# A change to a kernel

A Trainium2 kernel in raw Bass. Each change is traced through the code before it is run; then its result is given, and at the end why.

## The inputs

From the reference program:

~~~python
kernel_name = 'mk_seq_postln_d1_jaxref_r4_fa05a4'
~~~

The reference program's inputs, by name, type and shape:

~~~text
L0_attn_x: float32 [8, 1024, 256]
L0_attn_Wq: float32 [256, 256]
L0_attn_bq: float32 [256]
L0_attn_Wk: float32 [256, 256]
L0_attn_bk: float32 [256]
L0_attn_Wv: float32 [256, 256]
L0_attn_bv: float32 [256]
L0_attn_Wo: float32 [256, 256]
L0_attn_bo: float32 [256]
L0_ffn_router_w0: float32 [256, 32]
L0_ffn_wg0: float32 [32, 256, 128]
L0_ffn_wu0: float32 [32, 256, 128]
L0_ffn_wd0: float32 [32, 128, 256]
L0_ffn_router_w1: float32 [256, 32]
L0_ffn_wg1: float32 [32, 256, 128]
L0_ffn_wu1: float32 [32, 256, 128]
L0_ffn_wd1: float32 [32, 128, 256]
~~~

## The kernel

This version passes the check below. Parts that the changes do not touch are left out, as marked.

~~~python
import numpy as np
import concourse.bass as bass
from concourse import mybir
from contextlib import ExitStack
F32, BF16, I32, U32 = mybir.dt.float32, mybir.dt.bfloat16, mybir.dt.int32, mybir.dt.uint32
F32R = mybir.dt.float32r
ALU, ACT, AX = mybir.AluOpType, mybir.ActivationFunctionType, mybir.AxisListType
P = 128
L, D, H, DH = 1024, 256, 16, 16
DC = D // P
G = 4
HALF = 512
KC = L // P
UPB = H // G
STEPS = (L // HALF) * KC
SPB = UPB * STEPS
LEAD = STEPS + 10
NPART, NTERM = 2, 3
Q_RUNS, K_RUNS = ((0, 0, 1), (1, 0, 2)), ((0, 0, 2), (2, 0, 1))
ROWS = NTERM * DH
XROWS = ROWS + NPART
# ... lines 22 to 27 stand in the diff
PV_LAG = 2
TOP12 = -4096
EPS = 1e-5
NE, HID, NG, TOPK = 32, 128, 2, 2
RSQRT_SEED = 0x5F3759DF
def n_tiles(tokens):
# ... lines 34 to 41 left out
def schedule(nb):
    b_jobs, a_jobs = {}, {}
    put = lambda jobs, t, *job: jobs.setdefault(t, []).append(job)
    for b in range(nb):
        start, end = SPB * b, SPB * (b + 1)
        for u in range(UPB):
            put(b_jobs, start + STEPS * u - 7, "M", UPB * b + u)
# ... lines 49 to 55 left out
        for i in range(KC // 2):
            put(b_jobs, end + 48 + i, "T", b, i)
            put(a_jobs, end + 50 + i, "L", b, i)
# ... lines 59 to 61 left out
ROW = D + 1
NSET = 4
# ... lines 64 to 66 left out
QUARTER = L // QUARTERS
HEADS = (0, 2, 1, 3)
MAX_STEPS, NORM_STEPS, TOP_STEPS, ROUTE_STEPS, RANK_STEPS = 2, 2 * KC + 13, 2 * KC * NG + 2, 8, 11
SPLIT_STEPS = 8
SPILL_STEPS = 5
def home(nb):
    return nb * L - 2 * P
# ... lines 74 to 77 left out
def scatter_rows(pool, source, g, kk, index, dram):
    return pool.indirect_dma_start(dram["rows"][g], bass.IndirectOffsetOnAxis(ap=index, axis=0), source, None)
def attention_phase(nc, nb, dram, keep, cols):
# ... lines 81 to 101 left out
    with ExitStack() as ctx:
        sb = lambda name, shape, dt=F32: ctx.enter_context(nc.sbuf_tensor(name + "_sb", shape, dt))
        ps = lambda name, shape: ctx.enter_context(nc.psum_tensor(name, shape, F32))
        sem = lambda name: ctx.enter_context(nc.semaphore(name))
        x_t = sb("x_t", [P, DC, L])
        w_q, w_k, w_v, w_o = (sb(n, [P, DC, D]) for n in ("w_q", "w_k", "w_v", "w_o"))
        bias = sb("bias", [P, 3, DC])
        bo_row = sb("bo_row", [P, D])
        trig = sb("trig", [P, 2, L])
# ... lines 111 to 117 stand in the diff
        k_stack = [sb(f"k_stack{i}", [P, PAIRS_U, L]) for i in range(NSTK)]
        v_sb = [sb(f"v_sb{i}", [P, KC * H * VW + DH]) for i in range(2)]
        probs = [sb(f"probs{i}", [P, G, HALF]) for i in range(NPR)]
        maxima = [sb(f"maxima{i}", [P, 2, PAIRS_U * KC]) for i in range(2)]
        max_parts = sb("max_parts", [P, 2, NPART, PAIRS_U * KC])
        max_rows = sb("max_rows", [G * KC * NPART, P])
        o_raw = sb("o_raw", [P, 2, HALF])
        o_feat = [sb(f"o_feat{i}", [P, DC, L]) for i in range(2)]
        o_den = sb("o_den", [P, DC, L])
# ... lines 127 to 132 stand in the diff
        rstd, half_var, newton, shift = (sb(n, [P, KC]) for n in ("rstd", "half_var", "newton", "shift"))
        logits = sb("logits", [P, KC * NG, NE])
        top_val = sb("top_val", [P, KC * NG, 8])
        top_idx = sb("top_idx", [P, KC * NG, 8], U32)
        shifted = sb("shifted", [P, KC * NG * NE + KC * NG])
# ... lines 138 to 146 left out
        s_par, s_xt, s_y = sem("parameters_in"), sem("x_t_in"), sem("y_in")
        s_set, s_ones = sem("constants_made"), sem("ones_made")
        s_bfill, s_bdrain = sem("b_filled"), sem("b_drained")
        s_afill, s_adrain = sem("a_filled"), sem("a_drained")
        s_pv, s_ocp = sem("pv_done"), sem("o_copied")
        s_den = sem("den_moved")
        s_oraw = sem("o_raw_out")
        s_swap, s_parts = sem("swapped_in"), sem("parts_out")
        s_pool, s_mask = sem("pool_step"), sem("upper_parts_made")
        s_stack = [sem(f"stack_in{i}") for i in range(NSTK)]
        s_mrow = sem("max_rows_in")
        s_max, s_recip, s_norm = sem("max_parts_made"), sem("reciprocals_made"), sem("norm_step")
        s_scaled = sem("rows_scaled")
        s_top, s_route, s_rank = sem("top2_step"), sem("route_step"), sem("rank_step")
        s_x1 = sem("x1_out")
        s_eexp = sem("router_exp")
        s_blank, s_spill = sem("blank_out"), sem("spill_step")
        s_stage, s_marked = [sem(f"stage_in{i}") for i in range(2)], sem("stage_marked")
        s_list = keep["s_list"]
        block = ctx.enter_context(nc.Block())
        consts = keep["consts"]
        con = lambda name: consts[:, cols[name][0]:cols[name][0] + cols[name][1]]
        pool_no = {}
        k_step = lambda b, c: SPB * b + (-48, -16)[c]
        pool_order = []
        for b in range(nb):
            for c in range(DC):
                pool_order.append((k_step(b, c), "split", (b, c)))
            pool_order.append((SPB * b + 57, "bias_y", (b,)))
            pool_order.append((SPB * (b + 1) + 8, "norm_o", (b,)))
            pool_order.append((SPB * (b + 1) + 69, "choose", (b,)))
            pool_order.append((SPB * (b + 1) + 78, "rank_sums", (b,)))
            if b < nb - 1:
                for t in range(KC):
                    pool_order.append((SPB * (b + 2) + 27 + 4 * t, "list", (b, t)))
        pool_order.sort(key=lambda x: x[0])
        count = 0
        for _, name, args in pool_order:
            pool_no[(name, args)] = count
# ... lines 186 to 206 stand in the diff
            n = b * DC + c
            vec.wait_ge(s_pool, pool_no[("split", (b, c))] + 3 * (which + 1))
            if which == 0 and c == 1 and b >= 2:
# ... lines 210 to 215 stand in the diff
            at = pool_no[("norm_o", (b,))]
            eng.wait_ge(s_oraw, 16 * (G + 1) * UPB * (b + 1))
            eng.wait_ge(s_den, 16 * (2 + H) * (b + 1))
            for c in range(DC):
                o = o_feat[b % 2][:, c, :]
                eng.tensor_tensor(o, o, o_den[:, c, :], ALU.mult).then_inc(s_pool, 1)
                eng.wait_ge(s_pool, at + 2 * c + 1)
                eng.tensor_scalar(o, o, bias[:, 2, c:c + 1], None, ALU.add).then_inc(s_pool, 1)
        def choose(pool, b):
# ... lines 225 to 232 left out
            pool.tensor_scalar(keep["weight"][:, 0, :, tile], by(denom[:, :]), 0.5, None, ALU.mult).then_inc(s_route, 1)
# ... lines 234 to 236 left out
            pool.tensor_tensor(keep["weight"][:, 1, :, tile], by(exps[:, n * NE:]),
                               keep["weight"][:, 0, :, tile], ALU.mult).then_inc(s_route, 1)
        def rank_sums(pool, b):
# ... lines 240 to 246 left out
            pool.tensor_tensor(get(totals[:, :]), get(totals[:, :]),
                              keep["count"][:, :, :].unsqueeze(3).to_broadcast([P, NG, NE, KC]), ALU.add).then_inc(s_rank, 1)
            pool.wait_ge(s_rank, at + 4)
            pool.tensor_tensor(keep["count"][:, :, :], keep["count"][:, :, :],
                              get(incl[:, :])[:, :, :, KC - 1], ALU.add).then_inc(s_rank, 1)
            pool.wait_ge(s_rank, at + 5)
            pool.tensor_tensor(rr, rr, get(totals[:, :]).rearrange("p g e t -> p g t e"), ALU.add).then_inc(s_rank, 1)
            if b == nb - 1:
# ... lines 255 to 259 left out
                pool.tensor_tensor(far, far, keep["spill"][:, :, :].unsqueeze(2).to_broadcast([P, NG, KC, NE]),
                                   ALU.mult).then_inc(s_rank, 1)
                pool.wait_ge(s_rank, at + 8)
                pool.tensor_tensor(rr, rr, far, ALU.add).then_inc(s_rank, 1)
                at += 3
            pool.wait_ge(s_rank, at + 6)
# ... lines 266 to 290 stand in the diff
                sp.wait_ge(s_parts, 16 * 2 * (b * DC + c + 1))
                if u >= NSTK:
                    sp.wait_ge(s_bfill, b_no[("S", STEPS * (u - NSTK + 1) - 1, HEADS[-1])] + 1)
                sp.wait_ge(s_ones, 2 * NSTK)
                for stk, which, runs in ((q_stack, 0, Q_RUNS), (k_stack, 1, K_RUNS)):
                    src = dram["parts"][b * DC + c, which].rearrange("t (r j) l -> (t r) j l", j=2 * G)
                    for side in range(2):
                        head = (g % 2) * G + side
                        for term, part, n in runs:
                            lo = side * SIDE + term * DH
                            sp.dma_start(stk[u % NSTK][lo:lo + n * DH, :, :],
                                         src[part * DH:(part + n) * DH, head:head + G - 1:2, :]
                                         ).then_inc(s_stack[u % NSTK], 16)
            def max_row(u):
                sp.wait_ge(s_bdrain, b_no[("M", u)] + 1)
                n = PAIRS_U * KC
                for side in range(2):
                    for part in range(NPART):
                        row = side * SIDE + ROWS + part
                        lo = (side * NPART + part) * n
                        sp.dma_start(q_stack[u % NSTK][row:row + 1, :, :].rearrange("o j (t q) -> o (j t) q", q=P),
                                     max_rows[lo:lo + n, :]).then_inc(s_mrow, 16)
            def o_out(u):
# ... lines 314 to 317 left out
                for j in range(G):
                    lo = (g % 2) * G * DH + j * DH
                    sp.dma_start(o_feat[b % 2][lo:lo + DH, g // 2, :].rearrange("p (a l) -> p a l", a=2),
                                 o_raw[32 * j:32 * j + DH, :, :]).then_inc(s_oraw, 16)
                sp.dma_start(dram["den"][b, g * G:(g + 1) * G, :].rearrange("h (a l) -> h a l", a=2),
                             o_raw[DH:P:32, :, :]).then_inc(s_oraw, 16)
            def den_in(b):
                sp.wait_ge(s_oraw, 16 * (G + 1) * UPB * (b + 1))
# ... lines 326 to 328 left out
                sp.dma_start(den[:, :], dram["den"][b].rearrange("h (a l) -> (h a) l", a=P // H)).then_inc(s_den, 16)
            def den_out(b):
                sp.wait_ge(s_recip, b + 1)
                sp.dma_start(dram["inv"][b].rearrange("h (a l) -> (h a) l", a=P // H), den[:, :]).then_inc(s_den, 16)
                if b:
                    sp.wait_ge(s_pool, norm_o_done(b - 1))
                sp.wait_ge(s_den, 16 * ((2 + H) * b + 2))
                for h in range(H):
                    lo = h % (P // DH) * DH
                    sp.dma_start(o_den[lo:lo + DH, h * DH // P, :],
                                 dram["inv"][b, h:h + 1, :].to_broadcast([DH, L])).then_inc(s_den, 16)
            def blank(i):
                g, at = divmod(i * BLANK, NE)
                rows = dram["rows"][g][0:NE * region(nb), :].rearrange("(e r) w -> r e w", e=NE)
                if i == 0:
                    sp.wait_ge(s_ones, 2 * NSTK + 4)
                if at == 0:
                    spill = dram["rows"][g][NE * region(nb):, :].rearrange("(e r) w -> r e w", e=2)
                    sp.dma_start(spill[0:P], keep["blank"][:, :].unsqueeze(1).to_broadcast([P, 2, ROW])).then_inc(s_blank, 16)
                sp.dma_start(rows[0:P, at:at + BLANK, :], keep["blank"][:, :].unsqueeze(1).to_broadcast([P, BLANK, ROW])
                             ).then_inc(s_blank, 16)
            def next_x(b):
                sp.wait_ge(s_bfill, max(b_no[("K", b - 1, 1, QUARTERS - 1)], b_no[("V", b - 1, KC - 1)]) + 1)
                sp.dma_start(x_t[:, :, :], dram["x_t"][b]).then_inc(s_xt, 16)
            def residual(b):
# ... lines 354 to 359 stand in the diff
                sp.dma_start(dram["x1"][b * L:(b + 1) * L, :].rearrange("(t p) d -> p t d", p=P),
                             y[:, :, :]).then_inc(s_x1, 16)
            def stage_in(b, t):
                m = b * KC + t
                sp.wait_ge(s_x1, 16 * (b + 1))
                if m >= 2:
                    sp.wait_ge(s_list[t % 2], 16 * LISTS * (m // 2))
                sp.dma_start(stage[t % 2][:, :, 0:D], dram["x1"][m * P:(m + 1) * P, :].unsqueeze(1).to_broadcast([P, TOPK, D])
                             ).then_inc(s_stage[t % 2], 16)
            turns = []
            for i in range(n_blank):
                turns.append(((i + 1) * (n_steps - 8) / (n_blank + 1) + 0.5, 9, blank, (i,)))
            for b in range(nb):
                for c in range(DC):
                    t = k_step(b, c)
                    turns.append((t + 1, 0, swap, (b, c, 0)))
                    turns.append((t + 3, 0, swap, (b, c, 1)))
                    turns.append((t + 13, 0, parts_out, (b, c, 0)))
# ... lines 378 to 384 stand in the diff
                turns.append((SPB * (b + 1) + 48, 5, x1_out, (b,)))
                if b + 1 < nb:
                    turns.append((SPB * b + 3, 6, next_x, (b + 1,)))
                    for t in range(KC):
                        turns.append((SPB * (b + 2) + 27 + LISTS * (t - 1.5), 7, stage_in, (b, t)))
            for u in range(n_units):
                turns.append((STEPS * u - 6, 2, max_row, (u,)))
                turns.append((STEPS * (u + 1) + 2, 3, o_out, (u,)))
            turns.sort(key=lambda x: (x[0], x[1]))
            for _, _, transfer, args in turns:
# ... lines 395 to 398 left out
        def _(pool):
            for i in range(NSTK):
                for n, lo in enumerate((SIDE // 2, SIDE + SIDE // 2)):
                    pool.memset(k_stack[i][lo:lo + SIDE // 2, :, :], -1.0).then_inc(s_ones, 1)
            pool.wait_ge(s_ones, 2 * NSTK)
            pool.memset(v_sb[0][:, :], 1.0).then_inc(s_ones, 1)
            pool.wait_ge(s_ones, 2 * NSTK + 1)
            pool.memset(v_sb[1][:, :], 1.0).then_inc(s_ones, 1)
            pool.wait_ge(s_ones, 2 * NSTK + 2)
            pool.memset(ones_bf[:, :], 1.0).then_inc(s_ones, 1)
# ... lines 409 to 415 stand in the diff
                elif name == "split":
                    rotate(pool, *args, 0)
                    rotate(pool, *args, 1)
                    lower(pool, *args, 0)
# ... lines 420 to 426 stand in the diff
                    norm_o(pool, *args)
                elif name == "choose":
                    choose(pool, *args)
                elif name == "rank_sums":
                    rank_sums(pool, *args)
                elif name == "list":
# ... lines 433 to 439 left out
                    pool.tensor_copy(rows[:, :, D:ROW].bitcast(I32), keep["place"][:, :, m:m + 1]).then_inc(s_marked, 1)
                    pool.wait_ge(s_marked, m + 1)
                    for n, (g, kk) in enumerate((g, kk) for g in range(NG) for kk in range(TOPK)):
                        pool.wait_ge(s_pv, min(SPB * (b + 2) + 26 + LISTS * t + n, n_steps))
                        scatter_rows(pool, rows[:, kk, :], g, kk, listed[:, kk, g, at:at + 1], dram).then_inc(s_list[t % 2], 16)
# ... lines 445 to 459 stand in the diff
            def values(b, i):
                src = arrived()
                if b >= 2:
                    act.wait_ge(s_pv, SPB * (b - 1))
                act.activation(v_sb[b % 2][:, i * H * VW:(i + 1) * H * VW].rearrange("p (h d) -> p h d", d=VW)[:, :, 0:DH],
                               src[:, 0:D].rearrange("p (h d) -> p h d", d=DH), ACT.Copy).then_inc(s_bdrain, 1)
            def columns(b, i):
                src = arrived()
                act.wait_ge(s_parts, 16 * 2 * min((b + 2) * DC + 1, nb * DC))
                if i == 0 and b == nb - 1:
                    act.wait_ge(s_afill, a_no[("L", b - 1, KC // 2 - 1)] + 1)
                act.activation(x1_t[:, 2 * i:2 * i + 2, :, :], src[:, :].rearrange("p (a b c) -> p a b c", a=2, b=DC),
                               ACT.Copy).then_inc(s_bdrain, 1)
            def maxima_rows(u):
                src = arrived()
                if u:
# ... lines 476 to 481 stand in the diff
                        if t >= NPR:
                            act.wait_ge(s_pv, t - NPR + 1)
                        act.activation(probs[t % NPR][:, j, :], src[:, :], ACT.Exp,
                                       scale=float(DH) ** -0.5).then_inc(s_bdrain, 1)
                n = t - PV_LAG
                if 0 <= n < n_steps and n % KC == KC - 1:
                    done = n // KC
                    act.wait_ge(s_pv, n + 1)
                    if done >= 2 and done % 2 == 0:
                        act.wait_ge(s_oraw, 16 * (G + 1) * (done // 2))
                    act.activation(o_raw[:, done % 2, :], ps_o[:, :], ACT.Copy).then_inc(s_ocp, 1)
                for name, *args in b_jobs.get(t, []):
                    if name in ("Q", "K"):
                        features("QK".index(name), *args)
                    elif name == "V":
                        values(*args)
                    elif name == "T":
# ... lines 499 to 501 left out
                for b in range(nb):
                    i = t - SPB * (b + 1) - 43
                    if 0 <= i < KC // 2:
                        act.wait_ge(s_norm, NORM_STEPS * (b + 1))
                        for a in (2 * i, 2 * i + 1):
                            act.activation(y[:, a, :], y[:, a, :], ACT.Identity, bias=shift[:, a:a + 1],
# ... lines 508 to 512 left out
        def _(pe):
# ... lines 514 to 519 left out
                return ps_b[n % NBR]
            def a_tile():
                n = a_next[0]
                a_next[0] += 1
                if n >= NAR:
                    pe.wait_ge(s_adrain, n - NAR + 1)
# ... lines 526 to 534 stand in the diff
                                    start=dc == 0, stop=dc == DC - 1)
# ... lines 536 to 541 stand in the diff
                ins.then_inc(s_bfill, 1)
            def columns(b, i):
                out = b_tile()
                pe.wait_ge(s_scaled, KC * (b + 1))
                for a in range(2):
                    for dc in range(DC):
                        at = (a * DC + dc) * P
                        ins = pe.transpose(out[:, at:at + P], y[:, 2 * i + a, dc * P:(dc + 1) * P], con("ident"))
# ... lines 550 to 555 stand in the diff
            def project_out(b, i):
                out = a_tile()
                pe.wait_ge(s_pool, norm_o_done(b))
                for c in range(DC):
                    ins = pe.matmul(out[:, 0, 0:D], o_feat[b % 2][:, c, i * P:(i + 1) * P], w_o[:, c, :],
                                    start=c == 0, stop=c == DC - 1)
                ins.then_inc(s_afill, 1)
            def route(b, i):
                out = a_tile()
                pe.wait_ge(s_bdrain, b_no[("T", b, i)] + 1)
                for a in range(2):
                    for dc in range(DC):
                        ins = pe.matmul(out[:, 0, a * NG * NE:(a + 1) * NG * NE], x1_t[:, 2 * i + a, dc, :], router[:, dc, :],
# ... lines 569 to 578 left out
            def score_t(t, j):
                u, s = divmod(t, STEPS)
                qh, kc = divmod(s, KC)
                lo, jj = j % 2 * SIDE, j // 2
                out = b_tile()
                if s == 0 and j == HEADS[0]:
                    pe.wait_ge(s_mrow, 16 * 2 * NPART * (u + 1))
                pe.matmul(out[:, :], k_stack[u % NSTK][lo:lo + XROWS, jj, kc * P:(kc + 1) * P].bitcast(F32R),
                          q_stack[u % NSTK][lo:lo + XROWS, jj, qh * HALF:(qh + 1) * HALF].bitcast(F32R),
                          start=True, stop=True).then_inc(s_bfill, 1)
# ... lines 589 to 595 stand in the diff
                                k_stack[u % NSTK][lo:lo + ROWS, jj, kh * HALF:(kh + 1) * HALF].bitcast(F32R),
                                start=True, stop=True)
                if kh == 1:
                    ins.then_inc(s_afill, 1)
            def pv(t):
                u, s = divmod(t, STEPS)
# ... lines 602 to 606 left out
                if kc == 0 and t:
                    pe.wait_ge(s_ocp, t // KC)
                v = v_sb[b % 2]
                for j in range(G):
                    at = (kc * H + g * G + j) * VW
# ... lines 612 to 620 stand in the diff
                    out = a_tile() if in_a else None
                    for kh in range(2):
                        if in_a:
                            score(ta, 1 - k, kh, out)
                        if in_b:
# ... lines 626 to 628 left out
                for name, *args in b_jobs.get(t, []):
                    if name in ("Q", "K"):
                        features("QK".index(name), *args)
                    elif name == "V":
                        values(*args)
                    elif name == "T":
# ... lines 635 to 637 left out
                for name, *args in a_jobs.get(t, []):
                    if name == "O":
                        project_out(*args)
                    elif name == "L":
# ... lines 642 to 645 left out
        def _(vec):
            filled = [0]
            def arrived():
# ... lines 649 to 651 left out
            def add_heads(b, i):
                src = arrived()
                vec.wait_ge(s_pool, pool_no[("bias_y", (b,))] + 1)
                vec.tensor_tensor(y[:, i, :], src[:, 0, 0:D], y[:, i, :], ALU.add).then_inc(s_adrain, 1)
            def take_logits(b, i):
                src = arrived()
                n = 2 * NG * NE
                vec.tensor_copy(logits[:, 2 * NG * i:2 * NG * (i + 1), :],
                                src[:, 0, 0:n].rearrange("p (a e) -> p a e", e=NE)).then_inc(s_adrain, 1)
            def take_counts(b):
                src = arrived()
                vec.tensor_copy(totals[:, :].rearrange("p (g e t) -> p g t e", g=NG, t=KC),
                                src[:, 0, :].rearrange("p (g t e) -> p g t e", g=NG, t=KC)).then_inc(s_rank, 1)
                vec.tensor_copy(rank_of[:, :], src[:, 1, :]).then_inc(s_adrain, 1)
            def split_max(u):
                vec.wait_ge(s_adrain, a_no[("A", STEPS * (u + 1) - 1)] + 2)
# ... lines 668 to 675 left out
            def split_upper(b, c, which):
                upper(vec, b, c, which)
# ... lines 678 to 682 left out
            def norm(b):
# ... lines 684 to 695 left out
                vec.scalar_tensor_tensor(shift[:, :], mean_var[:, :, 0], -1.0, rstd[:, :], ALU.mult, ALU.mult).then_inc(s_norm, 1)
                yield 1
            def top2(b):
                n = KC * NG
                at = TOP_STEPS * b
                vec.wait_ge(s_adrain, a_no[("L", b, KC // 2 - 1)] + 1)
# ... lines 702 to 713 left out
            def route(b):
# ... lines 715 to 717 left out
                vec.tensor_reduce(denom[:, :], exps[:, 0:n * NE].rearrange("p (a e) -> p a e", e=NE), AX.X, ALU.add).then_inc(s_route, 1)
# ... lines 719 to 731 left out
            def ranks(b):
# ... lines 733 to 735 left out
                vec.tensor_tensor_scan(incl[:, :], con("scan"), totals[:, :], 0.0, ALU.mult, ALU.add).then_inc(s_rank, 1)
                yield 6
            def spill():
# ... lines 739 to 741 left out
                vec.scalar_tensor_tensor(move[:, :, :], keep["count"][:, :, :], float(region(nb)), number, ALU.is_gt, ALU.mult).then_inc(s_spill, 1)
# ... lines 743 to 750 left out
                vec.tensor_scalar(move[:, :, :], move[:, :, :], float(SPILL), float((NE + 1) * region(nb) - home(nb)), ALU.mult, ALU.add).then_inc(s_spill, 1)
                yield 1
                vec.wait_ge(s_spill, 4)
                vec.scalar_tensor_tensor(move[:, :, :], number, float(-region(nb)), move[:, :, :], ALU.mult, ALU.add).then_inc(s_spill, 1)
                yield 1
            def ranks_of_choices(b):
# ... lines 757 to 761 left out
                vec.tensor_reduce(keep["rank"][:, 0, :, half], ii, AX.X, ALU.add).then_inc(s_rank, 1)
                yield 6
                vec.tensor_reduce(keep["rank"][:, 1, :, half], rr, AX.X, ALU.add).then_inc(s_rank, 1)
# ... lines 765 to 769 left out
                vec.scalar_tensor_tensor(listed[:, :, :, half], keep["expert"][:, :, :, half], float(region(nb)),
                                         keep["rank"][:, :, :, half], ALU.mult, ALU.add).then_inc(s_rank, 1)
                yield 1
            chores = [(STEPS * u - 10, 0, split_max(u)) for u in range(n_units)]
            for b in range(nb):
                for c in range(DC):
                    if b or c:
                        chores += [(k_step(b, c) + 8, 0, split_upper(b, c, 0)), (k_step(b, c) + 11, 0, split_upper(b, c, 1))]
# ... lines 778 to 780 left out
            chores.append((SPB * nb + 79, 5, spill()))
            def between(t):
                room = 4 if 0 <= t + LEAD < n_steps else 1 << 30
                while True:
                    ready = [x for x in chores if x[0] <= t and (room > 0 or x[1] == 0)]
                    if not ready:
                        break
                    chore = min(ready, key=lambda x: (x[1] != 0, x[0]))
                    cost = next(chore[2], None)
                    if cost is None:
# ... lines 791 to 797 stand in the diff
                                  ALU.mult, ALU.add).then_inc(s_set, 1)
            vec.tensor_copy(tri_bf[:, :], con("tri")).then_inc(s_set, 1)
            vec.wait_ge(s_set, NSET)
            for which in range(2):
                rotate(vec, 0, 0, which)
                upper(vec, 0, 0, which)
            for which in range(2):
                lower(vec, 0, 0, which)
            for t in range(first, steps_end):
                if t == n_steps + 7:
                    vec.wait_ge(s_pool, pool_no[("norm_o", (nb - 1,))])
                    norm_o(vec, nb - 1)
                ta = t + LEAD
                if 0 <= ta < n_steps:
                    u, i = divmod(ta, STEPS)
                    if i == 0 and u >= 2:
                        vec.wait_ge(s_max, MAX_STEPS * (u - 1))
                    for k in range(2):
                        src = arrived()
                        vec.tensor_reduce(maxima[u % 2][:, 1 - k, i:i + 1], src[:, :, :].rearrange("p a q -> p (a q)"), AX.X,
                                          ALU.max).then_inc(s_adrain, 1)
                between(t)
                for name, *args in a_jobs.get(t, []):
                    if name == "O":
                        add_heads(*args)
                    elif name == "L":
# ... lines 824 to 829 left out
def inverse_root(vec, s_done, at, var, rstd, half_var, scratch):
    vec.tensor_scalar(half_var[:, :], var, EPS, None, ALU.add).then_inc(s_done, 1)
# ... lines 832 to 836 left out
    vec.tensor_scalar(rstd[:, :].bitcast(I32), rstd[:, :].bitcast(I32), -1.0, float(RSQRT_SEED), ALU.mult, ALU.add).then_inc(s_done, 1)
    yield 1
    for i in range(3):
        vec.wait_ge(s_done, at + 3 + 3 * i)
        vec.tensor_tensor(scratch[:, :], rstd[:, :], rstd[:, :], ALU.mult).then_inc(s_done, 1)
        yield 1
        vec.wait_ge(s_done, at + 4 + 3 * i)
        vec.scalar_tensor_tensor(scratch[:, :], scratch[:, :], -0.5, half_var[:, :], ALU.mult, ALU.mult).then_inc(s_done, 1)
        yield 1
        vec.wait_ge(s_done, at + 5 + 3 * i)
        vec.scalar_tensor_tensor(rstd[:, :], scratch[:, :], 1.5, rstd[:, :], ALU.add, ALU.mult).then_inc(s_done, 1)
        yield 1
def tables(tiles):
    cols, width = const_layout(tiles)
    out = np.zeros((P, width), np.float32)
    trig = np.zeros((P, 2, L), np.float32)
    put = lambda name, v: out.__setitem__((slice(None), slice(cols[name][0], cols[name][0] + cols[name][1])), v)
    inv_freq = (np.float32(1.0) / np.float32(10000.0) ** (np.arange(0, DH, 2, dtype=np.float32) / np.float32(DH))).astype(np.float32)
    angle = (np.arange(L, dtype=np.float32)[:, None] * inv_freq[None, :]).astype(np.float32).T
    dim = np.arange(P) // (P // DH)
    trig[:, 0] = np.cos(angle)[dim % (DH // 2)]
    trig[:, 1] = (np.sin(angle)[dim % (DH // 2)] * np.where(dim < DH // 2, np.float32(-1), np.float32(1))[:, None])
# ... lines 859 to 864 left out
    return out, trig
def host_arrays(inp, nb):
    x = np.ascontiguousarray(inp["attn_x"][:nb])
    by_dim = np.arange(D).reshape(DC, P // DH, DH).transpose(0, 2, 1).reshape(D)
    chunks = lambda w: np.ascontiguousarray(w.reshape(DC, P, -1).transpose(1, 0, 2))
    out = {
        "x_t": np.ascontiguousarray(x.transpose(0, 2, 1).reshape(nb, DC, P, L).transpose(0, 2, 1, 3)),
        "x": np.ascontiguousarray(x.reshape(nb, KC, P, D).transpose(0, 2, 1, 3)),
        "w_q": chunks(inp["attn_Wq"].T[:, by_dim]),
        "w_k": chunks(inp["attn_Wk"].T[:, by_dim]),
        "w_v": chunks(inp["attn_Wv"].T),
        "w_o": chunks(inp["attn_Wo"].T),
        "bias": np.ascontiguousarray(np.stack([inp["attn_bq"][by_dim], inp["attn_bk"][by_dim], inp["attn_bv"]])
                                     .reshape(3, DC, P).transpose(2, 0, 1)),
        "bo_row": np.ascontiguousarray(np.broadcast_to(inp["attn_bo"][None, :], (P, D))),
        "router": chunks(np.concatenate([inp["ffn_router_w0"], inp["ffn_router_w1"]], axis=1)),
    }
    out["consts"], out["trig"] = tables(n_tiles(nb * L))
    by_chunk = lambda w: w.reshape(NE, DC, P, HID).transpose(2, 0, 1, 3)
    for g in range(NG):
        out[f"w_gu{g}"] = np.ascontiguousarray(np.stack([by_chunk(inp[f"ffn_wg{g}"]), by_chunk(inp[f"ffn_wu{g}"])], axis=3))
        out[f"w_d{g}"] = np.ascontiguousarray(inp[f"ffn_wd{g}"].transpose(1, 0, 2))
    return out
def expert_phase(nc, nb, dram, keep, cols):
    tokens = nb * L
    NT = n_tiles(tokens)
    TT = nb * KC
# ... lines 892 to 900 left out
    def backs_at(n):
        span = NT - BACK_FROM - ADD_LAG - 3
        part = lambda i: min(TT, max(0, i) * TT // span)
        return range(part(n - NT - BACK_FROM), part(n - NT - BACK_FROM + 1))
    with ExitStack() as ctx:
        sb = lambda name, shape, dt=F32: ctx.enter_context(nc.sbuf_tensor(name + "_sb", shape, dt))
        ps = lambda name, shape: ctx.enter_context(nc.psum_tensor(name, shape, F32))
        sem = lambda name: ctx.enter_context(nc.semaphore(name))
        consts = keep["consts"]
# ... lines 910 to 950 left out
        s_wgu = [[sem(f"w_gu_in{g}_{c}") for c in range(WCHUNK)] for g in range(NG)]
        s_wd = [[sem(f"w_d_in{g}_{c}") for c in range(WCHUNK)] for g in range(NG)]
        s_route = sem("routing_step")
        s_tab, s_owner = sem("owners_transposed"), sem("owners_ready")
        s_cut, s_spare, s_spot = sem("cuts_ready"), sem("spare_places"), sem("spot_made")
        s_x = [sem(f"x_rows_in{i}") for i in range(NXG)]
        s_xt, s_xc = sem("x_transposed"), sem("x_cols_made")
        s_gu, s_silu, s_hid = sem("gate_up_done"), sem("gate_made"), sem("hidden_made")
        s_ht, s_htc, s_down, s_yr = sem("hidden_transposed"), sem("hidden_t_made"), sem("down_done"), sem("y_rows_made")
        s_placed = [sem(f"y_placed{i}") for i in range(NY)]
        s_back = [sem(f"back_in{i}") for i in range(NBK)]
        s_stage, s_marked = [sem(f"stage_in{i}") for i in range(NBK)], sem("stage_marked")
        s_listed = [sem(f"stage_listed{i}") for i in range(NBK)]
        s_add = sem("row_added")
        s_last = [sem(f"last_in{i}") for i in range(NB)]
        s_half, s_both = sem("second_choice_weighted"), sem("second_choice_added")
        s_norm, s_stat = sem("norm_step"), sem("row_statistics")
        s_scales, s_fin, s_out = sem("scales_ready"), sem("normalised"), keep["s_out"]
        block = ctx.enter_context(nc.Block())
        def load_weights(sp, g, c):
            w = DC * 2 * HID
            sp.dma_start(w_gu[g][:, c * WE * w:(c + 1) * WE * w],
                         dram[f"w_gu{g}"][:, c * WE:(c + 1) * WE].rearrange("p e c s h -> p (e c s h)")).then_inc(s_wgu[g][c], 16)
        def load_down(sp, g, c):
            at = down_at(g) + c * WE * D
            sp.dma_start(w_d[:, at:at + WE * D],
                         dram[f"w_d{g}"][:, c * WE:(c + 1) * WE].rearrange("p e d -> p (e d)")).then_inc(s_wd[g][c], 16)
# ... lines 978 to 982 left out
        def placed(eng, n):
            eng.wait_ge(s_placed[n % NY], 16 * (n // NY + 1))
        def list_used(eng, m):
            eng.wait_ge(s_listed[m % NBK], 16 * TOPK * (m // NBK + 1))
# ... lines 987 to 992 left out
        def load_rows(sp, n):
# ... lines 994 to 1000 left out
            if n >= NXG:
                sp.wait_ge(s_xt, n - NXG + 1)
# ... lines 1003 to 1005 left out
            sp.dma_start(x_rows[n % NXG][:, :], dram["rows"][g][bass.ds(at, P), :]).then_inc(s_x[n % NXG], 16)
# ... lines 1007 to 1049 left out
        def _(pool):
# ... lines 1051 to 1055 left out
            def list_stage(m):
# ... lines 1057 to 1061 left out
                pool.tensor_copy(rows[:, :, D:ROW].bitcast(I32), keep["place"][:, :, n:n + 1]).then_inc(s_marked, 1)
                pool.wait_ge(s_marked, m + 1)
                for kk in range(TOPK):
                    scatter_rows(pool, rows[:, kk, :], g, kk, keep["listed"][:, kk, g, at:at + 1], dram).then_inc(s_listed[m % NBK], 16)
# ... lines 1066 to 1072 left out
            for t in range(TT):
                pool.wait_ge(s_half, t + 1)
                pool.tensor_tensor(acc[:, t, :], acc[:, t, :], last[t % NB][:, 1, :], ALU.add).then_inc(s_both, 1)
        @block.scalar
        def _(act):
            def columns(n):
                act.wait_ge(s_xt, n + 1)
# ... lines 1080 to 1082 left out
            def load_back(t):
# ... lines 1084 to 1090 left out
                act.dma_start(acc[:, t, :], dram["x1"][t * P:(t + 1) * P, :]).then_inc(s_back[t % NBK], 16)
# ... lines 1092 to 1126 left out
        def _(pe):
# ... lines 1128 to 1130 left out
            def transpose_x(n):
# ... lines 1132 to 1136 left out
                ins.then_inc(s_xt, 1)
# ... lines 1138 to 1188 left out
        def _(vec):
# ... lines 1190 to 1237 left out
            def spares():
# ... lines 1239 to 1252 left out
                vec.scalar_tensor_tensor(flat.bitcast(I32), ps_id[:, :], con("pid"), flat, ALU.is_gt, ALU.mult).then_inc(s_spare, 1)
            spares()
            vec.wait_ge(s_spare, 1)
            def tile_work(n):
                if n < N:
# ... lines 1258 to 1265 left out
                    vec.tensor_tensor(hidden[n % 2][:, :], gate[n % 2][:, :], ps_g[n % 2][:, HID:2 * HID],
                                      ALU.mult).then_inc(s_hid, 1)
# ... lines 1268 to 1273 left out
                if 2 <= n:
# ... lines 1275 to 1278 left out
                    vec.tensor_copy(y_rows[m % NY][:, :], ps_y[m % 2][:, 0:D]).then_inc(s_yr, 1)
            def add_first(t):
                vec.wait_ge(s_back[t % NBK], 16 * 2 * (t // NBK + 1))
                for kk in range(TOPK):
                    if kk:
                        vec.wait_ge(s_add, TOPK * t + kk)
                    vec.scalar_tensor_tensor(acc[:, t, :], back[t % NBK][:, kk, 0:D], keep["weight"][:, kk, 0, t:t + 1], acc[:, t, :],
                                             ALU.mult, ALU.add).then_inc(s_add, 1)
# ... lines 1287 to 1290 left out
            def scales(b):
# ... lines 1292 to 1303 left out
                vec.scalar_tensor_tensor(shift[:, :], mean_var[:, :, 0], -1.0, rstd[:, :], ALU.mult, ALU.mult).then_inc(s_scales, 1)
# ... lines 1305 to 1310 left out
            for t in range(TT):
                vec.wait_ge(s_both, t + 1)
                vec.scalar_tensor_tensor(acc[:, t, :], last[t % NB][:, 0, :], keep["weight"][:, 0, 1, t:t + 1], acc[:, t, :],
                                         ALU.mult, ALU.add).then_inc(s_add, 1)
# ... lines 1315 to 1325 left out
def build(nc, nb, a):
    tokens = nb * L
    cols, width = const_layout(n_tiles(tokens))
    with ExitStack() as ctx:
        sb = lambda name, shape, dt=F32: ctx.enter_context(nc.sbuf_tensor(name + "_sb", shape, dt))
        keep = {
# ... lines 1332 to 1337 left out
            "consts": sb("consts", [P, width]),
            "blank": sb("blank", [P, ROW]),
            "place": sb("place", [P, TOPK, nb * KC], I32),
            "s_list": [ctx.enter_context(nc.semaphore(f"rows_listed{i}")) for i in range(2)],
            "s_out": ctx.enter_context(nc.semaphore("out_written")),
        }
        dram = dict(a)
        dram["parts"] = nc.dram_tensor("parts_dram", [nb * DC, 2, NPART, P, L], F32, kind="Internal").ap()
        dram["den"] = nc.dram_tensor("den_dram", [nb, H, L], F32, kind="Internal").ap()
        dram["inv"] = nc.dram_tensor("inv_dram", [nb, H, L], F32, kind="Internal").ap()
        dram["x1"] = nc.dram_tensor("x1_dram", [tokens, D], F32, kind="Internal").ap()
        dram["rows"] = [nc.dram_tensor(f"rows_dram{g}", [list_rows(nb), ROW], F32, kind="Internal").ap() for g in range(NG)]
        dram["y"] = [nc.dram_tensor(f"y_dram{g}", [tokens * TOPK + n_tiles(tokens) * P, D], F32, kind="Internal").ap() for g in range(NG)]
# ... lines 1351 to 1363 left out
~~~

## The check

Each version is built for the chip and then run in the instruction-level simulator with its race detector on. The run must end, and the outputs must be finite and agree with the reference within bounds. A version can fail by a data race, a semaphore race, a deadlock, NaN or inf, wrong values, a read of memory that it has not written, or a refusal by the build. The simulator fills memory that was never written with NaN and refuses most reads of bytes that still belong to an earlier tile.

## Change 1, to the kernel above

~~~diff
--- before.py
+++ after.py
@@ -22,6 +22,8 @@
 SIDE = P // 2
 PAIRS_U = G // 2
 STACK_DMAS = 2 * (len(Q_RUNS) + len(K_RUNS))
+FIRST_STACK_DMAS = 2 * NTERM * G
+FIRST_X, FIRST_Y = 16 * 3, 16 * 2
 NSTK = 3
 NBR, NAR, NPR = 3, 2, 3
 VW = DH + 1
@@ -111,7 +113,7 @@
         router = sb("router", [P, DC, NG * NE])
         feat_qk = sb("feat_qk", [P, 2, L])
         feat = [feat_qk[:, i, :] for i in range(2)]
-        swapped = sb("swapped", [P, L])
+        swapped_tile = sb("swapped", [P, L])
         parts = [sb(f"parts_{n}", [P, NPART, L]) for n in "qk"]
         x1_t = parts[0][:, :, :].rearrange("p n l -> p (n l)").rearrange("p (t c q) -> p t c q", c=DC, q=P)
         q_stack = [sb(f"q_stack{i}", [P, PAIRS_U, L]) for i in range(NSTK)]
@@ -127,6 +129,8 @@
         listed = keep["listed"]
         den = sb("den", [P, H * L // P])
         y = sb("y", [P, KC, D])
+        first_k_swapped = y[:, 0:L // D, :].rearrange("p t d -> p (t d)")
+        swapped_of = lambda b, c, which: first_k_swapped if (b, c, which) == (0, 0, 1) else swapped_tile[:, :]
         stage = [sb(f"stage{i}", [P, TOPK, ROW]) for i in range(2)]
         spilling = sb("spilling", [P, NG])
         stats, mean_var = sb("stats", [P, KC, 6]), sb("mean_var", [P, KC, 2])
@@ -186,21 +190,30 @@
             count += {"split": SPLIT_STEPS, "bias_y": 1, "norm_o": 2 * DC, "choose": 0, "rank_sums": 0, "list": 0}[name]
         norm_o_done = lambda b: pool_no[("norm_o", (b,))] + 2 * DC
         split_done = lambda n: pool_no[("split", divmod(n, DC))] + SPLIT_STEPS
+        stack_full = lambda u: 16 * (STACK_DMAS * (u // NSTK + 1) + (FIRST_STACK_DMAS - STACK_DMAS if u % NSTK == 0 else 0))
+        def wait_swapped(eng, b, c, which):
+            n = b * DC + c
+            if (n, which) == (0, 1):
+                eng.wait_ge(s_y, FIRST_Y)
+            else:
+                eng.wait_ge(s_swap, 16 * 2 * (2 * n + which + (n == 0)))
         def rotate(eng, b, c, which):
             at = pool_no[("split", (b, c))] + 3 * which
-            n = b * DC + c
             f = feat[which]
             eng.wait_ge(s_bdrain, b_no[("QK"[which], b, c, QUARTERS - 1)] + 1)
-            eng.wait_ge(s_swap, 16 * 2 * (2 * n + which + 1))
+            wait_swapped(eng, b, c, which)
+            swapped = swapped_of(b, c, which)
             eng.tensor_tensor(f[:, :], f[:, :], trig[:, 0, :], ALU.mult).then_inc(s_pool, 1)
-            eng.tensor_tensor(swapped[:, :], swapped[:, :], trig[:, 1, :], ALU.mult).then_inc(s_pool, 1)
+            eng.tensor_tensor(swapped, swapped, trig[:, 1, :], ALU.mult).then_inc(s_pool, 1)
             eng.wait_ge(s_pool, at + 2)
-            eng.tensor_tensor(f[:, :], f[:, :], swapped[:, :], ALU.add).then_inc(s_pool, 1)
+            eng.tensor_tensor(f[:, :], f[:, :], swapped, ALU.add).then_inc(s_pool, 1)
         def lower(eng, b, c, which):
             n = b * DC + c
             eng.wait_ge(s_mask, 2 * n + which + 1)
             if n:
                 eng.wait_ge(s_parts, 16 * 2 * n)
+            if n == 1:
+                eng.wait_ge(s_stack[0], stack_full(0))
             eng.tensor_tensor(parts[which][:, 1, :], feat[which][:, :], parts[which][:, 0, :],
                               ALU.subtract).then_inc(s_pool, 1)
         def upper(vec, b, c, which):
@@ -210,6 +223,8 @@
                 vec.wait_ge(s_afill, a_no[("L", b - 2, KC // 2 - 1)] + 1)
             if n:
                 vec.wait_ge(s_parts, 16 * 2 * n)
+            if n == 1:
+                vec.wait_ge(s_stack[0], stack_full(0))
             vec.tensor_scalar(parts[which][:, 0, :].bitcast(I32), feat[which][:, :].bitcast(I32), TOP12, None,
                               ALU.bitwise_and).then_inc(s_mask, 1)
         def norm_o(eng, b):
@@ -266,25 +281,44 @@
             pool.tensor_tensor(ii, rr, hot[0][:, :, :, :], ALU.mult).then_inc(s_rank, 1)
             pool.wait_ge(s_rank, at + 7)
             pool.tensor_tensor(rr, rr, hot[1][:, :, :, :], ALU.mult).then_inc(s_rank, 1)
+        def first_part(eng, which, part):
+            stk = (q_stack, k_stack)[which][0]
+            eng.wait_ge(s_ones, 2 * NSTK)
+            eng.wait_ge(s_mask, which + 1)
+            for side in range(2):
+                for jj in range(PAIRS_U):
+                    head = 2 * jj + side
+                    for term, of, n in (Q_RUNS, K_RUNS)[which]:
+                        for i in range(n):
+                            if of + i == part:
+                                lo = side * SIDE + (term + i) * DH
+                                eng.dma_start(stk[lo:lo + DH, jj, :], parts[which][head:P:2 * G, part, :]).then_inc(s_stack[0], 16)
         @block.sync
         def _(sp):
+            sp.dma_start(w_q[:], dram["w_q"][:]).then_inc(s_xt, 16)
+            sp.dma_start(bias[:], dram["bias"][:]).then_inc(s_xt, 16)
             sp.dma_start(x_t[:, :, :], dram["x_t"][0]).then_inc(s_xt, 16)
-            for dst, src in ((w_q, "w_q"), (bias, "bias"), (w_k, "w_k"), (consts, "consts"), (trig, "trig"), (w_v, "w_v"),
-                             (w_o, "w_o"), (bo_row, "bo_row"), (router, "router")):
+            sp.dma_start(w_k[:], dram["w_k"][:]).then_inc(s_xt, 16)
+            for dst, src in ((trig, "trig"), (consts, "consts"), (w_v, "w_v"), (w_o, "w_o"), (bo_row, "bo_row"), (router, "router")):
                 sp.dma_start(dst[:], dram[src][:]).then_inc(s_par, 16)
             def swap(b, c, which):
                 sp.wait_ge(s_bdrain, b_no[("QK"[which], b, c, QUARTERS - 1)] + 1)
-                if which == 1:
+                if which == 1 and (b, c) != (0, 0):
                     sp.wait_ge(s_pool, pool_no[("split", (b, c))] + 3)
                 elif (b, c) != (0, 0):
                     sp.wait_ge(s_pool, split_done(b * DC + c - 1))
+                arrived = s_y if (b, c, which) == (0, 0, 1) else s_swap
                 for lo, hi in ((0, P // 2), (P // 2, 0)):
-                    sp.dma_start(swapped[lo:lo + P // 2, :], feat[which][hi:hi + P // 2, :]).then_inc(s_swap, 16)
+                    sp.dma_start(swapped_of(b, c, which)[lo:lo + P // 2, :], feat[which][hi:hi + P // 2, :]).then_inc(arrived, 16)
             def parts_out(b, c, which):
                 sp.wait_ge(s_pool, pool_no[("split", (b, c))] + 7 + which)
                 sp.wait_ge(s_mask, 2 * (b * DC + c) + which + 1)
                 sp.dma_start(dram["parts"][b * DC + c, which].rearrange("t p l -> p t l"),
                              parts[which][:, :, :]).then_inc(s_parts, 16)
+            def first_stack():
+                first_part(sp, 1, 0)
+                sp.wait_ge(s_pool, SPLIT_STEPS)
+                first_part(sp, 1, 1)
             def stack(u):
                 b, g = divmod(u, UPB)
                 c = g // 2
@@ -354,6 +388,8 @@
                 if b:
                     sp.wait_ge(s_x1, 16 * b)
                     sp.wait_ge(s_bfill, b_no[("T", b - 1, KC // 2 - 1)] + 1)
+                else:
+                    sp.wait_ge(s_pool, SPLIT_STEPS)
                 sp.dma_start(y[:, :, :], dram["x"][b]).then_inc(s_y, 16)
             def x1_out(b):
                 sp.wait_ge(s_scaled, KC * (b + 1))
@@ -378,7 +414,10 @@
                     turns.append((t + 14, 0, parts_out, (b, c, 1)))
                     for g in (2 * c, 2 * c + 1):
                         u = UPB * b + g
-                        turns.append((max(t + 15, STEPS * (u - 2) + 1), 1, stack, (u,)))
+                        if u:
+                            turns.append((max(t + 15, STEPS * (u - 2) + 1), 1, stack, (u,)))
+                        else:
+                            turns.append((t + 12, 0, first_stack, ()))
                 turns.append((SPB * b + 54, 4, residual, (b,)))
                 turns.append((SPB * (b + 1) + 3, 4, den_in, (b,)))
                 turns.append((SPB * (b + 1) + 6, 4, den_out, (b,)))
@@ -409,7 +448,7 @@
             pool.wait_ge(s_ones, 2 * NSTK + 3)
             pool.memset(keep["blank"][:, :], 0.0).then_inc(s_ones, 1)
             pool.wait_ge(s_ones, 2 * NSTK + 4)
-            pool.wait_ge(s_par, 16 * 9)
+            pool.wait_ge(s_par, 16 * 6)
             for _, name, args in pool_order:
                 if name == "split" and args == (0, 0):
                     pool.wait_ge(s_pool, SPLIT_STEPS)
@@ -420,7 +459,7 @@
                     lower(pool, *args, 1)
                 elif name == "bias_y":
                     b, = args
-                    pool.wait_ge(s_y, 16 * (b + 1))
+                    pool.wait_ge(s_y, FIRST_Y + 16 * (b + 1))
                     pool.tensor_tensor(y[:, :, :], y[:, :, :], bo_row[:, :].unsqueeze(1).to_broadcast([P, KC, D]),
                                        ALU.add).then_inc(s_pool, 1)
                 elif name == "norm_o" and args != (nb - 1,):
@@ -445,15 +484,17 @@
         @block.scalar
         def _(act):
             filled = [0]
+            def first_stack():
+                first_part(act, 0, 0)
+                act.wait_ge(s_pool, SPLIT_STEPS - 1)
+                first_part(act, 0, 1)
             def arrived():
                 filled[0] += 1
                 act.wait_ge(s_bfill, filled[0])
                 return ps_b[(filled[0] - 1) % NBR]
             def features(which, b, c, q):
                 src = arrived()
-                if (b, c) == (0, 0):
-                    act.wait_ge(s_par, 16 * 9)
-                elif q == 0:
+                if q == 0 and (b, c) != (0, 0):
                     act.wait_ge(s_pool, split_done(b * DC + c - 1))
                 act.activation(feat[which][:, q * QUARTER:(q + 1) * QUARTER], src[:, 0:QUARTER], ACT.Identity,
                                bias=bias[:, which, c:c + 1]).then_inc(s_bdrain, 1)
@@ -476,6 +517,8 @@
                     act.wait_ge(s_mrow, 16 * 2 * NPART * u)
                 act.activation(max_rows[:, :], src[0:G * KC * NPART, 0:P], ACT.Copy).then_inc(s_bdrain, 1)
             for t in range(first, steps_end):
+                if t == k_step(0, 0) + 1:
+                    first_stack()
                 if 0 <= t < n_steps:
                     for j in HEADS:
                         src = arrived()
@@ -526,9 +569,7 @@
                 return ps_a[n % NAR]
             def features(which, b, c, q):
                 out = b_tile()
-                if b == 0:
-                    pe.wait_ge(s_par, 16 * 9)
-                pe.wait_ge(s_xt, 16 * (b + 1))
+                pe.wait_ge(s_xt, FIRST_X + 16 * (b + 1))
                 w = (w_q, w_k)[which]
                 for dc in range(DC):
                     ins = pe.matmul(out[:, 0:QUARTER], w[:, dc, c * P:(c + 1) * P], x_t[:, dc, q * QUARTER:(q + 1) * QUARTER],
@@ -536,6 +577,9 @@
                 ins.then_inc(s_bfill, 1)
             def values(b, i):
                 out = b_tile()
+                if (b, i) == (0, 0):
+                    pe.wait_ge(s_ones, 2 * NSTK + 3)
+                    pe.wait_ge(s_par, 16 * 6)
                 for dc in range(DC):
                     ins = pe.matmul(out[:, 0:D], x_t[:, dc, i * P:(i + 1) * P], w_v[:, dc, :],
                                     start=dc == 0, stop=dc == DC - 1)
@@ -550,6 +594,8 @@
                 ins.then_inc(s_bfill, 1)
             def maxima_rows(u):
                 out = b_tile()
+                if u == 0:
+                    pe.wait_ge(s_par, 16 * 6)
                 pe.wait_ge(s_max, MAX_STEPS * (u + 1))
                 pe.transpose(out[0:G * KC * NPART, 0:P], max_parts[:, :, :, :].rearrange("p s i n -> p (s i n)"),
                              con("ident")).then_inc(s_bfill, 1)
@@ -589,7 +635,7 @@
             def score(ta, side, kh, out):
                 u, i = divmod(ta, STEPS)
                 if i == 0 and kh == 0 and side == 1:
-                    pe.wait_ge(s_stack[u % NSTK], 16 * STACK_DMAS * (u // NSTK + 1))
+                    pe.wait_ge(s_stack[u % NSTK], stack_full(u))
                 jj, qt = divmod(i, KC)
                 lo = side * SIDE
                 ins = pe.matmul(out[:, kh, :], q_stack[u % NSTK][lo:lo + ROWS, jj, qt * P:(qt + 1) * P].bitcast(F32R),
@@ -612,9 +658,9 @@
                     ins = pe.matmul(ps_o[32 * j:32 * j + 32, :], v[:, at:at + 32], probs[t % NPR][:, j, :],
                                     start=kc == 0, stop=kc == KC - 1)
                 ins.then_inc(s_pv, 1)
-            pe.wait_ge(s_ones, 2 * NSTK + 3)
-            pe.wait_ge(s_set, NSET)
             for t in range(first, steps_end):
+                if t == 0:
+                    pe.wait_ge(s_set, NSET)
                 ta = t + LEAD
                 in_a, in_b = 0 <= ta < n_steps, 0 <= t < n_steps
                 for k in range(2):
@@ -791,7 +837,7 @@
                         chores.remove(chore)
                     else:
                         room -= cost
-            vec.wait_ge(s_par, 16 * 9)
+            vec.wait_ge(s_par, 16 * 6)
             vec.memset(keep["count"][:, :, :], float(P)).then_inc(s_set, 1)
             for kk in range(TOPK):
                 vec.tensor_scalar(keep["place"][:, kk, :], con("iota")[:, 0:nb * KC], float(TOPK * P), con("spots")[:, kk:kk + 1],
~~~

### Trace

1. Hunks, in order.
- Constants: FIRST_STACK_DMAS = 2·3·4 = 24, FIRST_X = 48, FIRST_Y = 32.
- `swapped` is renamed `swapped_tile`. `first_k_swapped` is a view of `y[:, 0:4, :]`, and `swapped_of` picks between them.
- New `stack_full` and `wait_swapped`; `rotate`, `lower` and `upper` are changed, the last two gaining an `n == 1` wait on `s_stack[0]`.
- `first_part` copies SBUF `parts` to stack 0 directly.
- Loads are split between `s_xt` (four) and `s_par` (six).
- `swap` for (0,0,1) targets `y` and counts on `s_y`. `first_stack` is added on sync.
- `residual(0)` waits on `s_pool`; the turns replace `stack(0)`.
- Pool, vector and PE waits on `s_par` become 16·6; the `s_y` wait is offset.
- Scalar gains `first_stack` and loses its `s_par` wait.
- PE waits on `s_ones`, `s_set` and `s_par` move.

2. Load counts. `s_xt` gets w_q, bias, x_t and w_k, 4·16 = 64, and `features` waits for FIRST_X + 16 = 64, the full sum, so partial completions of several DMAs cannot satisfy it. For b=1 the wait is 80, and `next_x(1)` is issued only after `s_bfill` shows K and V of b=0 done. `s_par` gets trig, consts, w_v, w_o, bo_row and router: 96 = 16·6.

3. Who read those tensors behind a removed wait? Scalar reads `bias` in `features` after `arrived()`, whose `s_bfill` comes from a PE matmul issued after `s_xt` ≥ 64. Vector and pool read `trig` after 96. PE reads `w_v` after the new wait in `values(0,0)`, and `con("ident")` first in `maxima_rows(0)`, which has its own wait. `w_o` and `router` come later in PE program order.

4. The removed PE wait on `s_ones`. `k_stack` rows 32..63 and 96..127 hold -1.0 from pool; PE reads them after `s_stack`, whose DMAs are issued after `s_ones` ≥ 6 in `first_part` and in `stack`. Both `v_sb` memsets and `ones_bf` give 9, and `values(0,0)` waits for 9; scalar overwrites `v_sb` only after the resulting fill. The `s_set` wait (4 = 1+2+1 increments) moves to t=0; `tri_bf` and the counts serve rank work after a batch's scores, so it is early enough.

5. Swap counts. (0,0,0) puts 32 on `s_swap`, and `wait_swapped` asks 32·(0+0+1) = 32. (0,0,1) puts 32 on `s_y`, which is awaited at 32. (0,1,0): 32·2 = 64, and the total is 64. (0,1,1): 96 against 96. The offset stays right afterwards. `bias_y` for b=0 waits 32+16 = 48, matching two swap DMAs plus `residual(0)`.

6. Is `y` safe as scratch? The view is 4·256 = 1024 elements per partition, the length of feat. `swap(0,0,1)` drops its wait for `s_pool` ≥ 3, but it no longer writes the tile that rotate 0 is using; it reads feat[1] after K's `s_bdrain`. Vector rewrites feat[1] only after `s_y` ≥ 32. `residual(0)` overwrites `y` after `s_pool` ≥ 8, past rotate 1's last read at step 6. `swap(0,1,0)` still waits for 8.

7. `first_part` counts. Q_RUNS gives term 0 part 0, term 1 part 0, term 2 part 1: three copies per (side, jj), so 12. K_RUNS gives terms 0, 1, 2 from parts 0, 1, 0, again 12. The sum is 24·16 = 384, and `stack_full(0)` = 16·(8+16) = 384. For u=3, 16·(16+16) = 512 = 384+128. For u=1, 128 as before.

8. Data mapping. `by_dim` puts dimension r of head h at partition 8r+h. `parts[which][head:P:8, part, :]` takes 16 partitions of one head. The old path took heads `head` and `head+2` with head = side; the new one uses 2·jj+side, which is the same. Destination `lo` = side·64+(term+i)·16 also matches. Both sides are [16, 1024] fp32. The partition step is in dim 0 of a DMA pattern, so the Trainium skill's warning about later dims stepping partitions does not apply; `o_raw[DH:P:32]` has the same form.

9. Is each part finished before being copied? Vector's order is rotate 0 (3), upper 0, rotate 1 (6), upper 1, lower 0 (7), lower 1 (8). Scalar copies Q part 0 after `s_mask` ≥ 1 and part 1 after `s_pool` ≥ 7. Sync copies K part 0 after `s_mask` ≥ 2 and part 1 after 8. Lower writes only `[:, 1, :]` while part 0 is being read, so the bytes are disjoint.

10. Are `parts` overwritten too early? For n=1, both `upper` and `lower` wait `s_parts` ≥ 32 and `s_stack[0]` ≥ 384. The next increments of `s_stack[0]`, for u=3, follow unit 0's last score, which is itself behind PE's 384 wait. For those vector and pool waits the threshold would already be met by the first 24 DMAs, as `stack(3)` needs their completion.

11. Deadlock. Scalar enters `first_stack` at t = -47, before the jobs of -47, and its wait for 7 needs rotate 1, hence K(0,0) drained by scalar itself. Were K's last quarter scheduled at -47 or later, scalar would block on itself; `first` above -47 would skip the copies. The Q/K puts and `first` are in lines left out. The printed facts are `k_step(0,0)` = -48 and `swap` placed from t+1 behind the last Q quarter; they fit features ending by -48 but do not prove it. Sync reaches its `first_stack` at -36, after both swaps at -47 and -45, and vector does its first split before its loop. PE's score 0 comes at -26, after these on every queue. No printed cycle is seen.

12. Weighing. Counts, byte ranges and mapping all agree. The riskiest access is the direct read of `parts` by 24 DMAs before split (0,1) rewrites them, closed by `s_stack[0]` ≥ 384 in both `upper` and `lower`. The remaining doubt is the unseen placement of K(0,0) against t = -47, which would hang the run. The forecast is that the version passes.

Verdict before the run: it passes the check (chance of passing: 83 in 100).

### Result

The version passed the check. It also gave the right result on a Trainium2 chip.

## Why change 1 passed

A near version failed with a data race:

~~~text
RaceCondition: Single-core race (core 0)
WRITE(v_sb0_sb) without proper synchronization with prior op WRITE(v_sb0_sb) which is Pool instruction #11, but this WRITE is only synchronized with Pool instructions through #10.
Prior Instruction I-1436 :  PL Memset wait:S[ones_made]>=6 out=[dt.float32@v_sb0_sb_set:[[2192, 128], [1, 2192]]] mode=Const constant=1065353216  update:S[ones_made]++1
Current Instruction I-3082 : ACT Activation wait:S[b_filled]>=18 out=[dt.float32@v_sb0_sb_set:[[2192, 128], [17, 16], [1, 16]]] in=[dt.float32@ps_b2_set:[[512, 128], [1, 256]], 0, 1, 0] func=ActivationFunctionType.Copy  update:S[b_drained]++1
~~~

From that version to this one (the hunks that bear on the fault; 8 others are left out):

~~~diff
--- before.py
+++ after.py
@@ -583,4 +579,5 @@
                 out = b_tile()
                 if (b, i) == (0, 0):
+                    pe.wait_ge(s_ones, 2 * NSTK + 3)
                     pe.wait_ge(s_par, 16 * 6)
                 for dc in range(DC):
@@ -664,5 +661,4 @@
             for t in range(first, steps_end):
                 if t == 0:
-                    pe.wait_ge(s_ones, 2 * NSTK + 3)
                     pe.wait_ge(s_set, NSET)
                 ta = t + LEAD
~~~

The most fragile place is the `v_sb` initialisation. Pool fills `v_sb[0]` with 1.0 by the memset that raises `s_ones` from 6 to 7. Scalar's `values` then writes the head columns over it. Scalar has no wait of its own on that memset; its only route is `arrived()`, that is PE's `s_bfill`.

In this version PE's `values` runs `pe.wait_ge(s_ones, 2 * NSTK + 3)`, value 9, before the first V fill. Every scalar write to `v_sb` is therefore behind both `v_sb` memsets and `ones_bf`.

The near version kept that wait under `if t == 0`, while V jobs for b=0 run at negative t. The message shows it: the scalar activation, waiting only for `b_filled` >= 18, writes `v_sb0_sb` against the memset that waits for `ones_made` >= 6, Pool instruction #11. It is ordered only through #10. That bound is likely scalar's wait for `s_ones` at 6 in `first_part`. A memset landing late would put 1.0 over the V values.

The rule comes from the message and the code: two writes by different engines to the same bytes need a semaphore path. The Trainium skill's architecture overview says likewise that engines run in parallel and synchronise only through semaphores. Sharing `s_xt` and `s_y` is safe, since the waits are for full sums: 64, 32, then 48.

The trace in hindsight. The forecast was right. Step 4 decided it: it names the wait for 9 in `values(0,0)` and scalar's dependence on the resulting fill, which is exactly what the near version lacked. Step 12 named a different access, the `parts` reads closed by 384, as riskiest; that closure also holds. Recounted: 64 on `s_xt`, 96 on `s_par`, 32 and 48 on `s_y`, 384 and 512 on `s_stack[0]`, 9 on `s_ones`, 4 on `s_set`. Step 11 rested on left-out lines for the placing of K(0,0) and for `first`; the pass settles that scalar does not block itself there. Step 4's placing of the `tri_bf` reads after t=0 also rested on unseen schedule lines, and the clean run supports it.

To carry over. When a start-up wait is moved later or into a loop over a schedule with negative steps, list every engine that was ordered through it, including one that only follows that engine's fills, and check that the new wait precedes the first such fill.
